# A change to a kernel

A Trainium2 kernel in raw Bass. Each change is traced through the code before it is run; then its result is given, and at the end why.

## The inputs

The reference program's inputs, by name, type and shape:

~~~text
L0_attn_a_x: float32 [1, 1024, 512]
L0_attn_a_wq: float32 [512, 512]
L0_attn_a_wk: float32 [512, 512]
L0_attn_a_wv: float32 [512, 512]
L0_attn_a_wo: float32 [512, 512]
L0_attn_b_Wq: float32 [4096, 512]
L0_attn_b_Wk: float32 [1024, 512]
L0_attn_b_Wv: float32 [1024, 512]
L0_attn_b_Wo: float32 [512, 4096]
L0_attn_b_q_norm_w: float32 [128]
L0_attn_b_k_norm_w: float32 [128]
L0_ffn_W_base: float32 [512, 512]
L0_ffn_b_base: float32 [512]
L0_ffn_W_router: float32 [8, 512]
L0_ffn_lora_A: float32 [8, 16, 512]
L0_ffn_lora_B: float32 [8, 512, 16]
~~~

## The kernel

This version passes the check below. Parts that the changes do not touch are left out, as marked.

~~~python
from contextlib import ExitStack
import numpy as np
import concourse.bass as bass
from concourse import mybir
F32 = mybir.dt.float32
F32R = mybir.dt.float32r
BF16 = mybir.dt.bfloat16
U32 = mybir.dt.uint32
ALU = mybir.AluOpType
ACT = mybir.ActivationFunctionType
AX = mybir.AxisListType
P = 128
T = 1024
C = 512
NT = T // P
KC = C // P
# ... lines 17 to 36 left out
def three_pass(pe, out, lhs, rhs, start, stop):
    (lh, ll), (rh, rl) = lhs, rhs
    pe.matmul(out, lh, rh, start=start, stop=False)
    pe.matmul(out, lh, rl, start=False, stop=False)
    return pe.matmul(out, ll, rh, start=False, stop=stop)
# ... lines 42 to 46 left out
ALIBI_CREDITED = ("split", "split_high", "split_o", "projected", "squared", "ms_ready", "rms_ready", "v_high",
                  "scaled", "qk_turned", "qk_high", "qk_low", "bias_ready", "scored", "shifted", "exped",
                  "recip_done", "normed_act", "normed_dve", "turned", "pt_high", "pt_low", "mixed", "o_out",
                  "o_high", "o_low", "out_done", "added")
def take_stats(dve, stats, x, i):
    tile, done = stats
    dve.bn_stats(tile[:, i, :], x[:, i, :]).then_inc(done, 1)
class LayerNorm:
    def __init__(self, nc, ctx, own, tag, x, xt_h, xt_l, weights, const, ps, banks=(4, 5), apart=False,
                 stats=None):
        def sb(name, shape, dt=F32):
            return own.enter_context(nc.sbuf_tensor(f"{tag}_{name}", shape, dt))
        def sem(name):
            return ctx.enter_context(nc.semaphore(f"{tag}_{name}"))
        self.x, self.xt_h, self.xt_l, self.weights, self.const = x, xt_h, xt_l, weights, const
# ... lines 62 to 70 left out
        self.raw_in = [sem(f"raw_in{k}") for k in range(len(weights) if apart else 1)]
        self.w_high = sem("w_high")
        self.w_low = sem("w_low")
        self.var_ready = sem("var_ready")
        self.rstd_ready = sem("rstd_ready")
        self.xn_ready = sem("xn_ready")
        self.transposed = sem("transposed")
        self.high_done = sem("high_done")
        self.low_done = sem("low_done")
    def load_weights(self, sp):
        for k, (src, _, _) in enumerate(self.weights):
            sp.dma_start(self.raw[k][:, :], src).then_inc(self.raw_in[k if self.apart else 0], 16)
    def on_vector(self, dve):
        x, xn, mean_var, rstd = self.x, self.xn, self.mean_var, self.rstd
        if not self.stats_given:
            for i in range(NT):
                take_stats(dve, (self.stats, self.stats_done), x, i)
        for i in range(NT):
            dve.wait_ge(self.stats_done, i + 1)
            dve.bn_aggr(mean_var[:, i, :], self.stats[:, i, :]).then_inc(self.stats_done, 1)
        dve.wait_ge(self.stats_done, 2 * NT)
        dve.tensor_scalar(self.var_eps[:, :], mean_var[:, :, 1], LN_EPS, None, ALU.add).then_inc(self.var_ready, 1)
        dve.wait_ge(self.rstd_ready, 1)
        for i in range(NT + 1):
            if i < NT:
                if i >= 2:
                    dve.wait_ge(self.transposed, i - 1)
                dve.tensor_scalar(xn[:, i % 2, :], x[:, i, :], mean_var[:, i, 0:1], rstd[:, i:i + 1],
                                  ALU.subtract, ALU.mult).then_inc(self.xn_ready, 1)
            if i >= 1:
                j = i - 1
                dve.wait_ge(self.high_done, j + 1)
                dve.tensor_tensor(self.xt_l[:, :, j * P:(j + 1) * P],
                                  self.bank[j % 2].rearrange("p (k t) -> p k t", k=KC),
                                  self.xt_h[:, :, j * P:(j + 1) * P].bitcast(F32), ALU.subtract).then_inc(self.low_done, 1)
    def on_pool(self, pool):
        for k, (_, high, low) in enumerate(self.weights):
            if k == 0:
                pool.wait_ge(self.var_ready, 1)
                pool.tensor_tensor(self.rstd[:, :], self.var_eps[:, :], self.const["neg_half"][:, 0:NT],
                                   ALU.pow).then_inc(self.rstd_ready, 1)
            pool.wait_ge(self.w_high, k + 1)
            pool.tensor_tensor(low, self.raw[k][:, :], high.bitcast(F32), ALU.subtract).then_inc(self.w_low, 1)
    def turn(self, pe, i):
        pe.wait_ge(self.xn_ready, i + 1)
        if i >= 2:
            pe.wait_ge(self.low_done, i - 1)
        for k in range(KC):
            last = pe.transpose(self.bank[i % 2][:, k * P:(k + 1) * P], self.xn[:, i % 2, k * P:(k + 1) * P],
                                self.const["ident"][:, :])
        last.then_inc(self.transposed, 1)
    def split_weights(self, act, first=0, end=None):
        for k in list(range(len(self.weights)))[first:end]:
            high = self.weights[k][1]
            if self.apart:
                act.wait_ge(self.raw_in[k], 16)
            elif k == 0:
                act.wait_ge(self.raw_in[0], 16 * len(self.weights))
            act.copy(high, self.raw[k][:, :]).then_inc(self.w_high, 1)
    def take(self, act, i):
        act.wait_ge(self.transposed, i + 1)
        act.copy(self.xt_h[:, :, i * P:(i + 1) * P],
                 self.bank[i % 2].rearrange("p (k t) -> p k t", k=KC)).then_inc(self.high_done, 1)
def layer_norm_block(nc, ctx, tag, x, xt_h, xt_l, weights, credited, const, ps, **options):
    with ExitStack() as own:
        norm = LayerNorm(nc, ctx, own, tag, x, xt_h, xt_l, weights, const, ps, **options)
        block = own.enter_context(nc.Block())
        @block.sync
        def _(sp):
            norm.load_weights(sp)
            start_at_one(sp, credited)
        @block.vector
        def _(dve):
            norm.on_vector(dve)
        @block.gpsimd
        def _(pool):
            norm.on_pool(pool)
        @block.tensor
        def _(pe):
            for i in range(NT):
# ... lines 151 to 159 stand in the diff
    with ExitStack() as own:
        def sb(name, shape, dt=F32):
            return own.enter_context(nc.sbuf_tensor(f"pa_{name}", shape, dt))
        prod = sb("prod", [P, 2, 4, C // 2])
        rot = sb("rot", [P, 2, 2 * C])
        part = sb("part", [P, 2, 3, 2 * C], BF16)
        stage = sb("stage", [P, 2, 3, 2 * KC, 2 * P], BF16)
        projected = sem("projected")
        prod_done = sem("prod_done")
        v_done = sem("v_done")
        rot_done = sem("rot_done")
        high_done = sem("high_done")
        rest1_done = sem("rest1_done")
# ... lines 173 to 186 stand in the diff
                        sp.dma_start(rows[n, :, 0:KC, 2 * h * P:2 * (h + 1) * P],
                                     stage[:, h % 2, a, n * KC:(n + 1) * KC, :]).then_inc(stored[h % 2], 16)
            for b in range(2):
                sp.wait_ge(stored[b], 16 * 6 * (NT // 4))
        @block.gpsimd
        def _(pool):
            norm.on_pool(pool)
        @block.tensor
        def _(pe):
            def project(i):
                if i >= 2:
                    pe.wait_ge(rot_done, i - 1)
                    pe.wait_ge(v_done, i - 1)
                cols = slice(i * P, (i + 1) * P)
                pe.wait_ge(norm.low_done, i + 1)
                for k in range(KC):
                    if i == 0:
                        pe.wait_ge(norm.w_low, k + 1)
                    for n in range(3):
                        last = three_pass(pe, ps[:, 3 * (i % 2) + n, :], (xt_h[:, k, cols], xt_l[:, k, cols]),
                                          (w_h[:, k, n * C:(n + 1) * C], w_l[:, k, n * C:(n + 1) * C]),
                                          k == 0, k == KC - 1)
                    if 1 + i * KC + k < NT:
                        norm.turn(pe, 1 + i * KC + k)
                last.then_inc(projected, 1)
            def turn(i):
# ... lines 213 to 220 stand in the diff
                    last.then_inc(transposed, 1)
            norm.turn(pe, 0)
            for i in range(NT + 1):
                if i < NT:
                    project(i)
                if i >= 1:
                    turn(i - 1)
        @block.scalar
        def _(act):
            norm.split_weights(act, 0, 2)
            for i in range(NT):
                norm.take(act, i)
                if i < 2:
                    norm.split_weights(act, 2 + i, 3 + i)
            for i in range(NT):
                act.wait_ge(projected, i + 1)
                if i >= 2:
                    act.wait_ge(rot_done, i - 1)
                for n in range(2):
                    odd = ps[:, 3 * (i % 2) + n, :].rearrange("p (m two) -> p m two", two=2)[:, :, 1]
                    for f in range(2):
                        last = act.activation(prod[:, i % 2, 2 * n + f, :], odd, ACT.Copy,
                                              scale=const["trig"][:, i, 2 * (1 - n) + 1 - f:2 * (1 - n) + 2 - f])
                last.then_inc(prod_done, 1)
                act.copy(v_all[:, i, :], ps[:, 3 * (i % 2) + 2, :]).then_inc(v_done, 1)
                act.wait_ge(rot_done, i + 1)
# ... lines 247 to 267 stand in the diff
                    dve.wait_ge(low_done, i - 1)
                for n in range(2):
                    even = ps[:, 3 * (i % 2) + n, :].rearrange("p (m two) -> p m two", two=2)[:, :, 0]
                    out = rot[:, i % 2, n * C:(n + 1) * C].rearrange("p (m two) -> p m two", two=2)
                    cos = const["trig"][:, i, 2 * (1 - n):2 * (1 - n) + 1]
                    sin = const["trig"][:, i, 2 * (1 - n) + 1:2 * (1 - n) + 2]
                    dve.scalar_tensor_tensor(out[:, :, 0], even, cos, prod[:, i % 2, 2 * n, :], ALU.mult, ALU.subtract)
                    last = dve.scalar_tensor_tensor(out[:, :, 1], even, sin, prod[:, i % 2, 2 * n + 1, :],
# ... lines 276 to 289 stand in the diff
A_BODY = 4
A_PARTS = 3
A_ROWS = 6 * DA
def blocks_a(k):
    kind, _, j = A_SETS[k]
    return {"edge": [(j, 0, 0), (j + 1, P, W + P), (j + 3, 3 * P, W)],
            "rest": [(j, 2 * P, 0)],
            "full": [(j, 0, 0), (j + 1, 0, W)]}[kind]
def rotary_attention_block(nc, ctx, v_all, o_all, wo_h, wo_l, credited, const, ps, parts_dram, wo_dram):
    def sem(name):
        return credited[name] if name in credited else ctx.enter_context(nc.semaphore(f"ra_{name}"))
    S = len(A_STEPS)
    SETS = len(A_SETS)
    UNITS = GA * NT
    PIECES = [(hh, i, c, span) for hh in range(GA) for i in range(NT) for c, span in enumerate(key_spans(i))]
    NP = len(PIECES)
    LAST_PIECE = 15
    SPLIT_AT, MAX_AT = 15, 16
    ROWS = A_ROWS + A_PARTS
    LINKS = 5
    FIRST_BANKS = (0, 1, 2, 3, 4, 5)
    PIECE_BANKS = (4, 5, 7)
    SHIFT = 4
    with ExitStack() as own:
        def sb(name, shape, dt=F32):
            return own.enter_context(nc.sbuf_tensor(f"ra_{name}", shape, dt))
        q_st = [sb(f"q_st{b}", [P, GA, T], BF16) for b in range(A_BODY)]
        k_st = [sb(f"k_st{b}", [P, GA, T], BF16) for b in range(A_BODY)]
        v4 = [sb(f"v4{b}", [P, NT, GA, 32]) for b in range(2)]
        pt = sb("pt", [P, 3, GA, 2 * W])
        mask = sb("mask", [P, P], BF16)
        part_max = sb("part_max", [P, 2, UNITS])
        row_max = sb("row_max", [P, UNITS])
        max_rest = sb("max_rest", [P, UNITS])
        max_part = sb("max_part", [P, A_PARTS, UNITS], BF16)
        max_rows = sb("max_rows", [P, P], BF16)
        o_rows = sb("o_rows", [P, 2, W])
        recip = sb("recip", [P, 4, GA])
        gate_pool = sb("gate_pool", [P, 2])
        wo_raw = sb("wo_raw", [P, 2, C])
        wo_in = [sem(f"wo_in{k}") for k in range(KC)]
        wo_high = sem("wo_high")
        wo_low = sem("wo_low")
        copied = sem("copied")
        loaded = [sem(f"loaded{b}") for b in range(A_BODY)]
        max_in = [sem(f"max_in{b}") for b in range(A_BODY)]
        made = sem("made")
        piece_scored = sem("piece_scored")
        piece_max = sem("piece_max")
        link = sem("link")
        max_turned = sem("max_turned")
        max_out = sem("max_out")
        scored = sem("scored")
        exped = sem("exped")
        mixed = sem("mixed")
        rows_out = sem("rows_out")
        rows_turned = sem("rows_turned")
        recip_done = sem("recip_done")
        heads_out = sem("heads_out")
        v4_zeroed = sem("v4_zeroed")
        ones_made = sem("ones_made")
        v4_ready = sem("v4_ready")
        block = own.enter_context(nc.Block())
        def count(each, it, g, n):
            return 1 + A_BODY * each * it + each * g + n
        def pieces_before(t):
            total = sum(k1 - k0 + W // 4 for _, _, _, (k0, k1) in PIECES)
            n, width = 0, 0
            while n < NP and width * LAST_PIECE < t * total:
                width += PIECES[n][3][1] - PIECES[n][3][0] + W // 4
                n += 1
            return n
        def jobs_at(tau, lag):
            return [(g, half) for g in range(A_BODY) for half in range(2)
                    if S * g + A_SET_END[1 if half == 0 else SETS - 1] + 2 + lag == tau]
        @block.sync
        def _(sp):
            def load(b, group):
                rows = [parts_dram[a].rearrange("(n g h d) t -> n g d h t", n=2, g=NGA + 2, h=GA) for a in range(A_PARTS)]
                for s, (qa, ka) in enumerate(((0, 0), (0, 1), (0, 2), (1, 0), (1, 1), (2, 0))):
# ... lines 370 to 402 left out
        def _(pool):
# ... lines 404 to 410 left out
            with pool.Fori(0, NGA // A_BODY) as it:
                for g in range(A_BODY):
                    pool.wait_ge(mixed, count(SETS, it, max(0, g - 1), 0))
                    pool.tensor_tensor(gate_pool[:, g % 2:g % 2 + 1], const["neg_half"][:, 0:1],
                                       const["neg_half"][:, 0:1], ALU.add)
# ... lines 416 to 513 left out
        def _(act):
            with act.Fori(0, NGA // A_BODY) as it:
                for tau in range(A_BODY * S + 3):
# ... lines 517 to 526 left out
                    for gg, half in jobs_at(tau, 0):
                        act.wait_ge(mixed, count(SETS, it, gg, 2 if half == 0 else SETS))
                        act.copy(o_rows[:, half, :], ps[:, 6, :]).then_inc(rows_out, 1)
# ... lines 530 to 583 left out
def rotary_output_block(nc, ctx, x, o_all, w_h, w_l, stats, const, ps):
    def sem(name):
        return ctx.enter_context(nc.semaphore(f"ro_{name}"))
    with ExitStack() as own:
        def sb(name, shape, dt=F32):
            return own.enter_context(nc.sbuf_tensor(f"ro_{name}", shape, dt))
# ... lines 590 to 595 left out
        added = sem("added")
        block = own.enter_context(nc.Block())
        @block.tensor
        def _(pe):
            for i in range(NT + 1):
# ... lines 601 to 607 left out
                if i >= 1:
                    j = i - 1
                    pe.wait_ge(low_done, j + 1)
                    if j >= 2:
                        pe.wait_ge(added, j - 1)
                    for k in range(KC):
                        last = three_pass(pe, ps[:, j % 2, :], (ot_h[:, k, j * P:(j + 1) * P], ot_l[:, k, j * P:(j + 1) * P]),
                                          (w_h[:, k, :], w_l[:, k, :]), k == 0, k == KC - 1)
                    last.then_inc(projected, 1)
        @block.scalar
        def _(act):
            for i in range(NT):
                act.wait_ge(turned, i + 1)
                act.copy(ot_h[:, :, i * P:(i + 1) * P],
                         ps[:, 4 + i % 2, :].rearrange("p (k t) -> p k t", k=KC)).then_inc(high_done, 1)
        @block.vector
        def _(dve):
            for i in range(NT + 1):
                if i < NT:
                    dve.wait_ge(high_done, i + 1)
                    dve.tensor_tensor(ot_l[:, :, i * P:(i + 1) * P],
                                      ps[:, 4 + i % 2, :].rearrange("p (k t) -> p k t", k=KC),
                                      ot_h[:, :, i * P:(i + 1) * P].bitcast(F32), ALU.subtract).then_inc(low_done, 1)
                if i >= 1:
                    j = i - 1
                    dve.wait_ge(projected, j + 1)
                    dve.tensor_tensor(x[:, j, :], ps[:, j % 2, :], x[:, j, :], ALU.add).then_inc(added, 1)
                    if j >= 1:
                        dve.wait_ge(added, j)
                        take_stats(dve, stats, x, j - 1)
            dve.wait_ge(added, NT)
            take_stats(dve, stats, x, NT - 1)
def ffn_block(nc, ctx, tag, norm, x, xt_h, xt_l, w_h, w_l, wb_h, wb_l, const, ps, bias_dram, stats=None, out_dram=None):
    def sem(name):
        return ctx.enter_context(nc.semaphore(f"{tag}_{name}"))
    N = C + ER + NE
    NA = ER + NE
    NH = 256
    with ExitStack() as own:
        def sb(name, shape, dt=F32):
            return own.enter_context(nc.sbuf_tensor(f"{tag}_{name}", shape, dt))
        bias = sb("bias", [P, C])
        hid = sb("hid", [P, NT, NA])
        top = sb("top", [P, NT, 8])
        top_i = sb("top_i", [P, NT, 8], U32)
        top_f = sb("top_f", [P, NT, 2])
        gap = sb("gap", [P, NT])
        gap_e = sb("gap_e", [P, NT])
        gap_s = sb("gap_s", [P, NT])
        w_top = sb("w_top", [P, NT, 2])
        sel = sb("sel", [P, 2, NT, NE])
        w_e = sb("w_e", [P, NT, NE])
        hw = sb("hw", [P, NT, ER])
        ht_h = sb("ht_h", [P, 2, P], F32R)
        ht_l = sb("ht_l", [P, 2, P], F32R)
        b_in = sem("b_in")
        hidden = sem("hidden")
        hid_out = sem("hid_out")
        step = sem("step")
        exp_done = sem("exp_done")
        gated = sem("gated")
        turned = sem("turned")
        ht_high = sem("ht_high")
        ht_low = sem("ht_low")
        summed = sem("summed")
        biased = sem("biased")
        added = sem("added")
        stored = sem("stored")
        block = own.enter_context(nc.Block())
        @block.sync
        def _(sp):
            norm.load_weights(sp)
            sp.dma_start(bias[:, :], bias_dram.partition_broadcast(P)).then_inc(b_in, 16)
            if out_dram is not None:
                for i in range(NT):
                    sp.wait_ge(added, i + 1)
                    sp.dma_start(out_dram[i * P:(i + 1) * P, :], x[:, i, :]).then_inc(stored, 16)
                sp.wait_ge(stored, 16 * NT)
        @block.gpsimd
        def _(pool):
            norm.on_pool(pool)
        @block.tensor
        def _(pe):
            def cols(i):
                return slice(i * P, (i + 1) * P)
            norm.turn(pe, 0)
            for i in range(NT):
# ... lines 695 to 723 stand in the diff
                    three_pass(pe, ps[:, j % 4, :], (ht_h[:, j % 2, :], ht_l[:, j % 2, :]),
# ... lines 725 to 733 stand in the diff
                act.copy(hid[:, i, :], ps[:, i % 4, NH - NA:NH]).then_inc(hid_out, 1)
            act.wait_ge(step, 1 + 2 * NT)
            act.activation(gap_e[:, :], gap[:, :], ACT.Exp).then_inc(exp_done, 1)
            for i in range(NT):
                act.wait_ge(turned, i + 1)
                if i >= 2:
                    act.wait_ge(summed, i - 1)
                act.copy(ht_h[:, i % 2, :], ps[:, 6 + i % 2, 0:P]).then_inc(ht_high, 1)
        @block.vector
        def _(dve):
            done = [0]
            def link(ins):
                done[0] += 1
# ... lines 747 to 755 stand in the diff
                link(dve.max_index(top_i[:, i, :], top[:, i, :], hid[:, i, ER:NA]))
            link(dve.tensor_tensor(gap[:, :], top[:, :, 1], top[:, :, 0], ALU.subtract))
            link(dve.tensor_copy(top_f[:, :, :], top_i[:, :, 0:2]))
            dve.wait_ge(exp_done, 1)
            link(dve.tensor_scalar(gap_s[:, :], gap_e[:, :], 1.0 / SCALING, 1.0 / SCALING, ALU.mult, ALU.add))
            link(dve.reciprocal(w_top[:, :, 0], gap_s[:, :]))
            link(dve.tensor_tensor(w_top[:, :, 1], gap_e[:, :], w_top[:, :, 0], ALU.mult))
            for r in range(2):
                link(dve.tensor_tensor(sel[:, r, :, :], const["iota"][:, :].unsqueeze(1).to_broadcast([P, NT, NE]),
                                       top_f[:, :, r].unsqueeze(2).to_broadcast([P, NT, NE]), ALU.is_equal))
                link(dve.tensor_tensor(sel[:, r, :, :], sel[:, r, :, :],
                                       w_top[:, :, r].unsqueeze(2).to_broadcast([P, NT, NE]), ALU.mult))
            link(dve.tensor_tensor(w_e[:, :, :], sel[:, 0, :, :], sel[:, 1, :, :], ALU.add))
            for i in range(NT):
# ... lines 770 to 775 stand in the diff
                    dve.wait_ge(ht_high, i + 1)
                    dve.tensor_tensor(ht_l[:, i % 2, :], ps[:, 6 + i % 2, 0:P], ht_h[:, i % 2, :].bitcast(F32),
                                      ALU.subtract).then_inc(ht_low, 1)
                if i >= 1:
                    j = i - 1
                    dve.wait_ge(summed, j + 1)
                    dve.tensor_tensor(x[:, j, :], ps[:, j % 4, :], x[:, j, :], ALU.add).then_inc(added, 1)
                    if stats and j >= 1:
                        dve.wait_ge(added, j)
                        take_stats(dve, stats, x, j - 1)
            if stats:
                dve.wait_ge(added, NT)
                take_stats(dve, stats, x, NT - 1)
def alibi_attention_block(nc, ctx, x, xt_h, xt_l, w_h, w_l, credited, const, ps, wqkv_dram, wo_dram):
    def sem(name):
        return credited[name] if name in credited else ctx.enter_context(nc.semaphore(f"ab_{name}"))
    U = GB * NT
    NG = groups_before_b(U)
    JOBS = U // 2
    PAIR = 2 * P
    ACT_TILES = (7,)
    NQ = GB * DB
    NW = NQ + 2 * DB
    with ExitStack() as own:
        def sb(name, shape, dt=F32):
            return own.enter_context(nc.sbuf_tensor(f"ab_{name}", shape, dt))
        raw = sb("raw", [P, 2, NW])
        wo_h = sb("wo_h", [P, GB, C], F32R)
        wo_l = sb("wo_l", [P, GB, C], F32R)
        qt_h = sb("qt_h", [P, GB, T], F32R)
        qt_l = sb("qt_l", [P, GB, T], F32R)
        kt_h = sb("kt_h", [P, T], F32R)
        kt_l = sb("kt_l", [P, T], F32R)
        v_h = sb("v_h", [P, NT, DB], F32R)
        v_l = sb("v_l", [P, NT, DB], F32R)
        nat = sb("nat", [P, 2, GB + 1, DB])
        squares = sb("squares", [P, GB + 1, DB], BF16)
        sq_sum = sb("sq_sum", [P, NT, GB + 1])
        ms_eps = sb("ms_eps", [P, NT, GB + 1])
        rms = sb("rms", [P, NT, GB + 1])
        prob = sb("prob", [P, 3, T])
        pt_h = sb("pt_h", [P, 2, NT, PAIR], F32R)
        pt_l = sb("pt_l", [P, 2, NT, PAIR], F32R)
        o_raw = sb("o_raw", [P, 2, PAIR])
        bias = sb("bias", [P, T])
        neg_max = sb("neg_max", [P, U])
        sums = sb("sums", [P, U])
        recip = sb("recip", [P, U])
        gate = sb("gate", [P, U])
        gate_pool = sb("gate_pool", [P, GB + KC + JOBS])
        raw_in = [sem(f"raw_in{b}") for b in range(2)]
        split = sem("split")
        split_high = sem("split_high")
        split_o = sem("split_o")
        projected = sem("projected")
        squared = sem("squared")
        ms_ready = sem("ms_ready")
        rms_ready = sem("rms_ready")
        v_high = sem("v_high")
        scaled = sem("scaled")
        qk_turned = sem("qk_turned")
        qk_high = sem("qk_high")
        qk_low = sem("qk_low")
        bias_ready = sem("bias_ready")
        scored = sem("scored")
        shifted = sem("shifted")
        exped = sem("exped")
        recip_done = sem("recip_done")
        normed_act = sem("normed_act")
        normed_dve = sem("normed_dve")
        turned = sem("turned")
        zeroed = sem("zeroed")
        pt_high = sem("pt_high")
        pt_low = sem("pt_low")
        mixed = sem("mixed")
        o_out = sem("o_out")
        o_high = sem("o_high")
        o_low = sem("o_low")
        out_done = sem("out_done")
        added = sem("added")
# ... lines 856 to 888 left out
        def _(pool):
            def carry_wait(n):
                pool.tensor_tensor(gate_pool[:, n:n + 1], const["neg_half"][:, 0:1], const["neg_half"][:, 0:1], ALU.add)
            with pool.Fori(0, KVB) as g:
# ... lines 893 to 895 left out
                for n in range(JOBS):
                    k = n // 2 % KC
                    buf = raw[:, k % 2, 0:C] if n < 8 else raw[:, k % 2, :]
                    high, low, done = (wo_h, wo_l, split_o) if n < 8 else (w_h, w_l, split)
# ... lines 900 to 907 left out
                    else:
                        pool.wait_ge(split_high, 1 + 8 * g + n // 2 + 1)
                        pool.tensor_tensor(low[:, k, :], buf, high[:, k, :].bitcast(F32), ALU.subtract).then_inc(done, 1)
# ... lines 911 to 918 left out
        def _(pe):
            pe.wait_ge(zeroed, 2)
            with pe.Fori(0, KVB) as g:
                def project(i):
                    if i == 0:
                        pe.wait_ge(split, 1 + KC * g)
                    if i < 2:
                        pe.wait_ge(added, 1 + NT * g)
                    if i >= 2:
                        pe.wait_ge(scaled, 1 + NT * g + i - 1)
                    cols = slice(i * P, (i + 1) * P)
                    b0 = 2 * (i % 2)
                    for k in range(KC):
                        three_pass(pe, ps[:, b0, :], (xt_h[:, k, cols], xt_l[:, k, cols]),
                                   (w_h[:, k, 0:NQ], w_l[:, k, 0:NQ]), k == 0, k == KC - 1)
                        last = three_pass(pe, ps[:, b0 + 1, 0:2 * DB], (xt_h[:, k, cols], xt_l[:, k, cols]),
# ... lines 935 to 946 left out
                def score(v):
# ... lines 948 to 952 left out
                    for c, (k0, k1) in enumerate(key_spans(i)):
                        k1 = max(k1, k0 + PAIR)
                        last = three_pass(pe, ps[:, 2 * (v % 2) + c, 0:k1 - k0],
# ... lines 956 to 971 left out
                def mix(job, part):
# ... lines 973 to 977 left out
                    for j in range(part * (pair + 1), (part + 1) * (pair + 1)):
                        at = place(pair, j)
                        last = three_pass(pe, ps[:, 7, 0:PAIR], (v_h[:, j, :], v_l[:, j, :]),
# ... lines 981 to 984 left out
                def project_out(i):
# ... lines 986 to 991 left out
                    if i >= 4:
                        pe.wait_ge(added, 1 + NT * g + i - 3)
                    for h in range(GB):
                        last = three_pass(pe, ps[:, i % 4, :],
# ... lines 996 to 1015 left out
        def _(act):
            with act.Fori(0, KVB) as g:
                def squares_of(i):
# ... lines 1019 to 1025 left out
                    act.copy(v_h[:, i, :], ps[:, b0 + 1, DB:2 * DB]).then_inc(v_high, 1)
                def take_qk(i):
                    act.wait_ge(qk_turned, 1 + NT * g + i + 1)
                    act.copy(qt_h[:, :, i * P:(i + 1) * P], ps[:, 4, :].rearrange("p (h t) -> p h t", h=GB))
                    act.copy(kt_h[:, i * P:(i + 1) * P], ps[:, 5, 0:P]).then_inc(qk_high, 1)
# ... lines 1031 to 1035 left out
                for s in range(U + 4):
                    if 0 <= s - 2 < U:
                        v = s - 2
                        job, col = v // 2, (v % 2) * P
                        for k, (j0, nb) in enumerate(key_groups(v % NT)):
# ... lines 1041 to 1044 left out
                            act.copy(pt_h[:, job % 2, s0:s0 + nb, col:col + P],
# ... lines 1046 to 1051 left out
                    if s < U:
                        w = P * (s % NT + 1)
                        act.wait_ge(shifted, 1 + U * g + s + 1)
                        act.activation(prob[:, s % 3, 0:w], prob[:, s % 3, 0:w], ACT.Exp, bias=neg_max[:, s:s + 1],
                                       scale=-1.0, accum_out=sums[:, s:s + 1]).then_inc(exped, 1)
                    job = finished(s)
                    if job is not None:
                        act.wait_ge(mixed, 1 + JOBS * g + job + 1)
                        act.wait_ge(o_low, 1 + JOBS * g + max(0, job - 1))
                        act.copy(o_raw[:, job % 2, :], ps[:, 7, 0:PAIR]).then_inc(o_out, 1)
        @block.vector
        def _(dve):
# ... lines 1064 to 1066 left out
            with dve.Fori(0, KVB) as g:
                def take_qk_low(i):
                    dve.wait_ge(qk_high, 1 + NT * g + i + 1)
                    cols = slice(i * P, (i + 1) * P)
                    dve.tensor_tensor(qt_l[:, :, cols], ps[:, 4, :].rearrange("p (h t) -> p h t", h=GB),
                                      qt_h[:, :, cols].bitcast(F32), ALU.subtract)
                    dve.tensor_tensor(kt_l[:, cols], ps[:, 5, 0:P], kt_h[:, cols].bitcast(F32), ALU.subtract).then_inc(qk_low, 1)
                def add_out(i):
                    if i == 0:
                        dve.wait_ge(added, 1 + NT * g)
                    dve.wait_ge(out_done, 1 + NT * g + i + 1)
                    dve.tensor_tensor(x[:, i, :], ps[:, i % 4, :], x[:, i, :], ALU.add).then_inc(added, 1)
                for i in range(NT + 1):
                    if i < NT:
                        dve.wait_ge(squared, 1 + NT * g + i + 1)
                        dve.tensor_scalar(ms_eps[:, i, :], sq_sum[:, i, :], 1.0 / DB, RMS_EPS, ALU.mult, ALU.add).then_inc(ms_ready, 1)
# ... lines 1083 to 1094 left out
                for s in range(U + 4):
# ... lines 1096 to 1098 left out
                    if s < U:
                        i = s % NT
                        w = P * (i + 1)
                        if i == 0:
                            dve.wait_ge(shifted, 1 + U * g + s)
                            dve.tensor_scalar(bias[:, :], const["rel"][:, :], const["slopes"][:, bass.ds(g * GB + s // NT, 1)],
# ... lines 1105 to 1109 left out
                        dve.tensor_tensor_reduce(out=prob[:, s % 3, 0:w],
                                                 in0=ps[:, 2 * (s % 2):2 * (s % 2) + 2, :].rearrange("p a b -> p (a b)")[:, 0:w],
                                                 in1=bias[:, SLIDE - i * P:T], scale=-1.0, scalar=3e38,
                                                 op0=ALU.add, op1=ALU.min,
# ... lines 1114 to 1136 left out
def hybrid_layer_kernel(nc, ins, out_dram):
    with ExitStack() as ctx:
        def sb(name, shape, dt=F32):
            return ctx.enter_context(nc.sbuf_tensor(name, shape, dt))
# ... lines 1141 to 1152 left out
        ps = ctx.enter_context(nc.psum_tensor("ps", [P, 8, W], F32))
# ... lines 1154 to 1157 left out
        def with_xt(tag, w_drams, use, merged=True, **options):
            with ExitStack() as own:
                xt_h = own.enter_context(nc.sbuf_tensor(f"{tag}_xt_h", [P, KC, T], F32R))
                xt_l = own.enter_context(nc.sbuf_tensor(f"{tag}_xt_l", [P, KC, T], F32R))
                parts, pieces = [], []
                for m, dram in enumerate(w_drams):
                    rows, n = dram.shape
                    high, low = (own.enter_context(nc.sbuf_tensor(f"{tag}_w{m}_{part}", [P, rows // P, n], F32R))
# ... lines 1166 to 1168 left out
                if merged:
                    norm = LayerNorm(nc, ctx, own, f"{tag}n", x, xt_h, xt_l, pieces, const, ps, **options)
                    use(norm, xt_h, xt_l, *parts)
                else:
                    layer_norm_block(nc, ctx, f"{tag}n", x, xt_h, xt_l, pieces, b_credited, const, ps, **options)
                    use(xt_h, xt_l, *parts)
# ... lines 1175 to 1179 left out
        def ffn(tag, stats=None, next_stats=None, out=None):
            with_xt(tag, [ins["wf"], ins["wb"]], lambda norm, h, l, w_h, w_l, wb_h, wb_l: ffn_block(
                nc, ctx, tag, norm, x, h, l, w_h, w_l, wb_h, wb_l, const, ps, ins["bf"], next_stats, out), stats=stats)
        with ExitStack() as rotary:
# ... lines 1184 to 1207 left out
            wo_h = rotary.enter_context(nc.sbuf_tensor("wao_h", [P, KC, C], F32R))
            wo_l = rotary.enter_context(nc.sbuf_tensor("wao_l", [P, KC, C], F32R))
# ... lines 1210 to 1262 left out
~~~

## The check

Each version is built for the chip and then run in the instruction-level simulator with its race detector on. The run must end, and the outputs must be finite and agree with the reference within bounds. A version can fail by a data race, a semaphore race, a deadlock, NaN or inf, wrong values, a read of memory that it has not written, or a refusal by the build. The simulator fills memory that was never written with NaN and refuses most reads of bytes that still belong to an earlier tile.

## Change 1, to the kernel above

~~~diff
--- before.py
+++ after.py
@@ -151,9 +151,9 @@
                 norm.turn(pe, i)
         @block.scalar
         def _(act):
-            norm.split_weights(act)
             for i in range(NT):
                 norm.take(act, i)
+                norm.split_weights(act, i, i + 1)
 def rotary_projection_block(nc, ctx, norm, xt_h, xt_l, w_h, w_l, v_all, credited, const, ps, parts_dram, x_in):
     def sem(name):
         return ctx.enter_context(nc.semaphore(f"pa_{name}"))
@@ -173,14 +173,23 @@
         mid_done = sem("mid_done")
         low_done = sem("low_done")
         transposed = sem("transposed")
-        staged = sem("staged")
+        staged_dve = sem("staged_dve")
+        staged_act = sem("staged_act")
         stored = [sem(f"stored{b}") for b in range(2)]
         block = own.enter_context(nc.Block())
+        def take_part(eng, copy, done, i, a):
+            n = 3 * i + a
+            eng.wait_ge(transposed, n + 1)
+            if i % 2 == 0 and i >= 4:
+                eng.wait_ge(stored[i // 2 % 2], 16 * 6 * (i // 4))
+            copy(stage[:, i // 2 % 2, a, :, (i % 2) * P:(i % 2 + 1) * P],
+                 ps[:, 6 + n % 2, :].bitcast(BF16).rearrange("p (m t) -> p m t", t=P)).then_inc(done, 1)
         @block.sync
         def _(sp):
             start_at_one(sp, credited)
             for h in range(NT // 2):
-                sp.wait_ge(staged, 6 * (h + 1))
+                sp.wait_ge(staged_dve, 2 * (h + 1))
+                sp.wait_ge(staged_act, 4 * (h + 1))
                 for a in range(3):
                     for n in range(2):
                         rows = parts_dram[a].rearrange("(n m p) t -> n p m t", n=2, p=P)
@@ -213,8 +222,10 @@
                 pe.wait_ge(low_done, i + 1)
                 for a in range(3):
                     n = 3 * i + a
-                    if n >= 2:
-                        pe.wait_ge(staged, n - 1)
+                    if a == 2:
+                        pe.wait_ge(staged_dve, i + 1)
+                    elif i >= 1:
+                        pe.wait_ge(staged_act, 2 * i - 1 + a)
                     for m in range(2 * KC):
                         last = pe.transpose(ps[:, 6 + n % 2, m * 64:(m + 1) * 64].bitcast(BF16),
                                             part[:, i % 2, a, m * P:(m + 1) * P], const["ident_bf"][:, :])
@@ -247,21 +258,18 @@
                 if i >= 2:
                     act.wait_ge(transposed, 3 * (i - 1))
                 act.copy(part[:, i % 2, 0, :], rot[:, i % 2, :]).then_inc(high_done, 1)
+                if i >= 1:
+                    take_part(act, act.copy, staged_act, i - 1, 1)
                 act.wait_ge(rest1_done, i + 1)
                 act.copy(part[:, i % 2, 1, :], rot[:, i % 2, :]).then_inc(mid_done, 1)
+                if i >= 1:
+                    take_part(act, act.copy, staged_act, i - 1, 2)
+            take_part(act, act.copy, staged_act, NT - 1, 1)
+            take_part(act, act.copy, staged_act, NT - 1, 2)
         @block.vector
         def _(dve):
             dve.wait_ge(x_in, 16 * NT)
             norm.on_vector(dve)
-            def take(i):
-                for a in range(3):
-                    n = 3 * i + a
-                    dve.wait_ge(transposed, n + 1)
-                    if i % 2 == 0 and i >= 4:
-                        dve.wait_ge(stored[i // 2 % 2], 16 * 6 * (i // 4))
-                    dve.tensor_copy(stage[:, i // 2 % 2, a, :, (i % 2) * P:(i % 2 + 1) * P],
-                                    ps[:, 6 + n % 2, :].bitcast(BF16).rearrange("p (m t) -> p m t", t=P)
-                                    ).then_inc(staged, 1)
             for i in range(NT):
                 dve.wait_ge(prod_done, i + 1)
                 if i >= 2:
@@ -276,14 +284,14 @@
                                                     ALU.mult, ALU.add)
                 last.then_inc(rot_done, 1)
                 if i >= 1:
-                    take(i - 1)
+                    take_part(dve, dve.tensor_copy, staged_dve, i - 1, 0)
                 dve.wait_ge(high_done, i + 1)
                 dve.tensor_tensor(rot[:, i % 2, :], rot[:, i % 2, :], part[:, i % 2, 0, :],
                                   ALU.subtract).then_inc(rest1_done, 1)
                 dve.wait_ge(mid_done, i + 1)
                 dve.tensor_tensor(part[:, i % 2, 2, :], rot[:, i % 2, :], part[:, i % 2, 1, :],
                                   ALU.subtract).then_inc(low_done, 1)
-            take(NT - 1)
+            take_part(dve, dve.tensor_copy, staged_dve, NT - 1, 0)
 A_SETS = [("edge", 0, 0), ("rest", 0, 2), ("full", 1, 0), ("full", 1, 2), ("edge", 1, 4), ("rest", 1, 6)]
 A_STEPS = [(k, h) for k, (kind, _, _) in enumerate(A_SETS) for h in (range(0, GA, 2) if kind == "rest" else range(GA))]
 A_SET_END = [max(t for t, (k, _) in enumerate(A_STEPS) if k == n) for n in range(len(A_SETS))]
@@ -695,29 +703,31 @@
                 if i + 1 < NT:
                     norm.turn(pe, i + 1)
                 pe.wait_ge(norm.low_done, i + 1)
-                if i == 0:
-                    pe.wait_ge(norm.w_low, KC)
                 if i >= 4:
                     pe.wait_ge(hid_out, i - 3)
                 for k in range(KC):
+                    if i == 0:
+                        pe.wait_ge(norm.w_low, k + 1)
                     last = three_pass(pe, ps[:, i % 4, 0:NH], (xt_h[:, k, cols(i)], xt_l[:, k, cols(i)]),
                                       (w_h[:, k, N - NH:N], w_l[:, k, N - NH:N]), k == 0, k == KC - 1)
                 last.then_inc(hidden, 1)
-            for i in range(NT + 1):
-                if i < NT:
-                    if i < 4:
-                        pe.wait_ge(hid_out, NT - 3 + i)
+            for s in range(NT + 2):
+                if s < NT:
+                    if s < 4:
+                        pe.wait_ge(hid_out, NT - 3 + s)
                     else:
-                        pe.wait_ge(added, i - 3)
+                        pe.wait_ge(added, s - 3)
                     for k in range(KC):
-                        three_pass(pe, ps[:, i % 4, :], (xt_h[:, k, cols(i)], xt_l[:, k, cols(i)]),
+                        three_pass(pe, ps[:, s % 4, :], (xt_h[:, k, cols(s)], xt_l[:, k, cols(s)]),
                                    (w_h[:, k, 0:C], w_l[:, k, 0:C]), k == 0, False)
+                if 1 <= s <= NT:
+                    i = s - 1
                     pe.wait_ge(gated, i + 1)
                     if i >= 2:
                         pe.wait_ge(ht_low, i - 1)
                     pe.transpose(ps[:, 6 + i % 2, 0:P], hw[:, i, :], const["ident"][:, :]).then_inc(turned, 1)
-                if i >= 1:
-                    j = i - 1
+                if s >= 2:
+                    j = s - 2
                     pe.wait_ge(ht_low, j + 1)
                     if j == 0:
                         pe.wait_ge(norm.w_low, KC + 1)
@@ -725,9 +735,10 @@
                                (wb_h[:, 0, :], wb_l[:, 0, :]), False, True).then_inc(summed, 1)
         @block.scalar
         def _(act):
-            norm.split_weights(act)
+            norm.split_weights(act, 0, 1)
             norm.take(act, 0)
             for i in range(NT):
+                norm.split_weights(act, i + 1, i + 2)
                 if i + 1 < NT:
                     norm.take(act, i + 1)
                 act.wait_ge(hidden, i + 1)
@@ -747,9 +758,6 @@
                 ins.then_inc(step, 1)
                 dve.wait_ge(step, done[0])
             norm.on_vector(dve)
-            dve.wait_ge(b_in, 16)
-            for i in range(NT):
-                dve.tensor_tensor(x[:, i, :], x[:, i, :], bias[:, :], ALU.add).then_inc(biased, 1)
             for i in range(NT):
                 dve.wait_ge(hid_out, i + 1)
                 link(dve.max(top[:, i, :], hid[:, i, ER:NA]))
@@ -770,6 +778,9 @@
                 dve.tensor_tensor(hw[:, i, :].rearrange("p (e r) -> p e r", e=NE),
                                   hid[:, i, 0:ER].rearrange("p (e r) -> p e r", e=NE),
                                   w_e[:, i, :].unsqueeze(2).to_broadcast([P, NE, NR]), ALU.mult).then_inc(gated, 1)
+            dve.wait_ge(b_in, 16)
+            for i in range(NT):
+                dve.tensor_tensor(x[:, i, :], x[:, i, :], bias[:, :], ALU.add).then_inc(biased, 1)
             dve.wait_ge(biased, NT)
             for i in range(NT + 1):
                 if i < NT:
~~~

### Trace

1. The diff, hunk by hunk.
 - `layer_norm_block`, scalar: `split_weights(act)` becomes one piece after each `take`; touches `w_high`, `raw_in`.
 - `pa`: `staged` becomes `staged_dve` and `staged_act`; new `take_part` copies PSUM banks 6/7 to `stage`; the store loop waits on both counts.
 - `pa` tensor: the `transposed` group waits on the new pair before it reuses a bank.
 - `pa` scalar: takes parts 1 and 2 of tile i-1. `pa` vector: takes part 0; the old `take` goes.
 - `ffn_block` tensor, first loop: `w_low` is awaited per k at i == 0. Second loop: skewed over s, with 0 <= s < NT + 2.
 - `ffn_block` scalar: weight splits are spread over the `hidden` loop.
 - `ffn_block` vector: the bias add on `x` moves behind the gate products.

2. `layer_norm_block`: does a split behind `take` starve anything? `take(0)` waits `transposed` >= 1, which needs `xn_ready` from VectorE, which needs `rstd_ready` from Pool. Pool issues the rstd op after `var_ready` alone, before its first `w_high` wait. No link of this chain needs a split, so ScalarE reaches all the splits. The loop offers 8 slots, and a slice past the end of the list is empty.

3. Bank reuse in `pa`, with n = 3i + a in bank 6 + n % 2. The previous owner is n-2.
 - i=0: n=0 and n=1 wait for nothing. n=2 (a=2) reuses n=0, taken by VectorE as its first: `staged_dve` >= 1.
 - i=3: a=0 is n=9, owner n=7 (tile 2, part 1), ScalarE's 5th take; the wait is `2 * i - 1 + a` = 5. a=1 is n=10, owner n=8, 6th take; the wait is 6. a=2 is n=11, owner n=9, VectorE's 4th; the wait is 4.
 - i=7: the waits are 13, 14 and 8, for takes 13, 14 and 8.
 Each wait names its owner exactly, so TensorE never writes a bank that another engine still reads. VectorE's and ScalarE's concurrent takes are of neighbouring n, hence different banks.

4. Can those banks still hold the norm's data at n=0? `turn(0)` waits the local `low_done` >= 1, made by VectorE after its whole `norm.on_vector`, whose subtractions follow ScalarE's `high_done`. That closes the handover whichever banks the omitted constructor options name.

5. `stage` reuse. At i=4 the first writer in each engine waits `stored[0]` >= 16*6*1 = 96, the six DMAs of h=0; at i=6 it waits `stored[1]` >= 96. Tiles 5 and 7 follow on the same engines. The h=2 DMAs start only at `staged_dve` >= 6 and `staged_act` >= 12, after both engines passed their waits at i=4, so no later increment stands in for an earlier one. The h waits count two VectorE and four ScalarE takes per pair of tiles, which matches. The Trainium skill (DMA page) makes the full increment the sign that all data has landed, and 96 is the full count of six DMAs.

6. Does the removal of VectorE's part 1 and 2 takes lose an order for `part[:, i % 2, 2, :]`? At tile i it overwrites what `turn(i-2)` read, complete at `transposed` >= 3(i-1). The remaining take in the same iteration waits `transposed` >= 3(i-1)+1, which is stronger. Closed.

7. Does `pa` cycle? ScalarE at tile i waits `transposed` >= 3(i-1)+2 after `high_done`. TensorE's a=0 and a=1 of tile i-1 need `low_done` i and `staged_act` up to 2(i-1), all produced in earlier iterations. Its a=2 needs `staged_dve` >= i, which VectorE makes right after `rot_done` and before it waits `high_done`. ScalarE then waits `rest1_done` i+1, made by VectorE after that take. Every wait looks backwards; no cycle. `act.copy` from PSUM as bf16 into bf16 SBUF is a legal read, since ScalarE may read PSUM in any dtype.

8. `ffn_block`, how many weight pieces? The first loop uses `w_low` k+1 for KC pieces, and the removed line `pe.wait_ge(norm.w_low, KC)` gated all of wf; `pe.wait_ge(norm.w_low, KC + 1)` gates wb. So wf is pieces 0 to 3 and wb is piece 4. Pool increments `w_low` once per piece, after `w_high` k+1, and ScalarE increments `w_high` once per `act.copy` in `split_weights`. The lines that build `pieces` are left out, but these counts fix the mapping.

9. First trips of the new ScalarE program:
 - `norm.split_weights(act, 0, 1)`: piece 0, `w_high` = 1.
 - `norm.take(act, 0)`.
 - i=0: `norm.split_weights(act, i + 1, i + 2)`: piece 1, `w_high` = 2; `take(act, 1)`; then `act.wait_ge(hidden, i + 1)`, that is `hidden` >= 1.
 Pieces 2, 3 and 4 belong to i=1, 2 and 3, behind that wait.

10. What makes `hidden` 1? TensorE at i=0 turns tile 1, passes `norm.low_done` >= 1, then runs k=0..3. k=0 waits `w_low` >= 1, k=1 waits >= 2, k=2 waits >= 3. `last.then_inc(hidden, 1)` stands outside the k loop, after k=3, which waits `w_low` >= 4. Is there another source of `w_low` = 3? Pool stands at `pool.wait_ge(self.w_high, k + 1)` with k=2, i.e. `w_high` >= 3, while ScalarE has made 2. No other line increments `w_high` or `w_low` of this norm, and neither is in the credited list.

 The circle is: ScalarE waits `hidden` 1; TensorE waits `w_low` 3; Pool waits `w_high` 3; ScalarE's third split is queued behind its own wait. It holds on every schedule. The rotary block splits pieces 0 and 1 first and the other two before its first `projected` wait, and its `take(1)` needs only `w_low` 1, so it never met this.

11. The rest of `ffn_block`, briefly. In the second loop, s=4 waits `added` >= 1, from `summed` 1, issued at s=2 by `j = s - 2`; that looks backwards. Banks 0 to 3 are held by at most three open tiles. The transposes at `i = s - 1` in banks 6/7 still wait `ht_low` i-1. The bias add now follows the gates but precedes `dve.wait_ge(biased, NT)` and every add into `x`; between the norm's reads and there, no printed VectorE line uses `x`.

12. Weighing: the handover in `pa` closes in every count. The `ffn_block` circle of step 10 needs no particular timing: the first FFN stops with TensorE at k=2 of its first tile, before any value from it can be wrong. The forecast is a deadlock.

Verdict before the run: it deadlocks (chance of passing: 3 in 100).

### Result

The version deadlocked.

~~~text
DeadlockException: Deadlock detected!
simulate(): machine quiescent with 44 timeline(s) still parked — deadlock:
  core 0 I-5170: parked on SemWait { wait: SyncWait { sync_type: semaphore, id: 196, ant_name: Some("f1n_w_high"), wait_mode: sem_ge_imm, wait_value: Some(3), wait_reg: None }, receive_overhead_ns: 35 }
  core 0 I-5197: parked on SemWait { wait: SyncWait { sync_type: semaphore, id: 197, ant_name: Some("f1n_w_low"), wait_mode: sem_ge_imm, wait_value: Some(3), wait_reg: None }, receive_overhead_ns: 29 }
  core 0 I-5504: parked on SemWait { wait: SyncWait { sync_type: semaphore, id: 205, ant_name: Some("f1_hidden"), wait_mode: sem_ge_imm, wait_value: Some(1), wait_reg: None }, receive_overhead_ns: 8 }
[cut]
~~~

## Trying a fix

Step 10 found this circle: Pool is parked on `f1n_w_high` 3, TensorE on `f1n_w_low` 3, ScalarE on `f1_hidden` 1. The message is cut. All KC pieces of wf must be split before the first `hidden` wait; only wb's piece may follow it.

~~~diff
--- before.py
+++ after.py
@@ -739,5 +739,5 @@
             norm.take(act, 0)
             for i in range(NT):
-                norm.split_weights(act, i + 1, i + 2)
+                norm.split_weights(act, 1 if i == 0 else KC + i - 1, KC + i)
                 if i + 1 < NT:
                     norm.take(act, i + 1)
~~~

At i=0 the slice is now pieces 1 to 3, so `w_high` reaches 4 before the `hidden` wait and Pool can make `w_low` 4. At i=1 it is piece 4, and later slices are empty, so wb still reaches `w_low` KC + 1. No piece is split twice and no space is added. The risk is a hidden fault in the skewed second loop or the later layer norm; the counts of both close on paper. Chance of passing: 90 in 100.

The patched version passed the check.

The run confirms that the patched version ends with outputs inside the bounds; it was not run on a chip. It cures the fault: all of wf is split with no dependence on `hidden`. It gives up the spread of pieces 2 and 3 over the `hidden` loop, and puts tile 1's `take` behind three splits. Piece 4 is still split behind the first `hidden` wait. The other hunks passed only together, so none is proven alone.

## Why change 1 failed

The rule comes from the code: an engine's wait must not stand in front of the work that the wait depends on. The starting kernel called `norm.split_weights(act)` before the loop, so no split stood behind a `hidden` wait. A chip would hang too: the Trainium skill's page on hangs names unsatisfiable semaphore waits as a cause, and its PSUM page makes ScalarE's queue strict FIFO. A chip was not run.

The trace in hindsight. The forecast of a deadlock was right. Step 10 decided it, resting on the piece order of step 9, and both hold. Step 8 rested on left-out lines for the building of `pieces`, and inferred four pieces of wf and one of wb from the waits; the parked waits and the passing run agree with it. The code behind steps 2 to 7, and the skewed second loop and moved bias add of step 11, remain unchanged in the patched version, which passed the same check. The trace named no second fault, and none showed.

To carry over. When weight splits are spread over a loop in which the splitting engine also waits on a result made from them, count, whether the consumer waits per piece or once for all, how many pieces the splitting engine has issued before its first wait on that consumer's result, and compare with all the pieces that result needs.
